# A change to a kernel

A Trainium2 kernel in raw Bass. Each change is traced through the code before it is run; then its result is given, and at the end why.

## The inputs

From the reference program:

~~~python
kernel_name = 'mk_prb_d1_jaxref_r8_8d8976'
~~~

The reference program's inputs, by name, type and shape:

~~~text
L0_attn_x: float32 [16, 256, 128]
L0_attn_Wq: float32 [1024, 128]
L0_attn_Wk: float32 [1024, 128]
L0_attn_Wv: float32 [1024, 128]
L0_attn_Wa: float32 [1024, 128]
L0_attn_ba: float32 [1024]
L0_attn_Wb: float32 [16, 128]
L0_attn_bb: float32 [16]
L0_attn_Wg: float32 [16, 128]
L0_attn_bg: float32 [16]
L0_attn_WaR: float32 [1024, 128]
L0_attn_baR: float32 [1024]
L0_attn_Wo: float32 [128, 1024]
L0_attn_ln_w: float32 [128]
L0_attn_ln_b: float32 [128]
L0_ffn_w1_w: float32 [512, 128]
L0_ffn_w1_s: float32 [512]
L0_ffn_w2_w: float32 [512, 128]
L0_ffn_w2_s: float32 [512]
L0_ffn_h1_w: float32 [512, 512]
L0_ffn_h1_s: float32 [512]
L0_ffn_h2_w: float32 [512, 512]
L0_ffn_h2_s: float32 [512]
L0_ffn_w3_w: float32 [128, 512]
L0_ffn_w3_s: float32 [128]
~~~

## The kernel

This version passes the check below. Parts that the changes do not touch are left out, as marked.

~~~python
import math
from contextlib import ExitStack
import numpy as np
import concourse.bass as bass
from concourse import mybir
F32 = mybir.dt.float32
I32 = mybir.dt.int32
ALU = mybir.AluOpType
ACT = mybir.ActivationFunctionType
AX = mybir.AxisListType
P = 128
B, T, DM = 16, 256, 128
H, DH = 16, 64
DI = H * DH
HID = 512
C = 128
NB = T // C
NBLK = B * NB
PAIRS = H // 2
SUB = 32
NS = C // SUB
MID = SUB // 2 - 1
BASE = 16
BASE_LOG = 4
NJ = C // BASE
LEVELS = 3
CH = 4
EPS = 1e-5
NORM_MIN2 = 1e-24
NORM_SHIFT = 20
EXP_MAX = 180.0
FFN_TOK = 512
GROUPS = B * T // FFN_TOK
K_ID, K_STRICT, K_INCL, K_STRICT2, K_BD, K_NEG = 0, 1, 2, 3, 4, 5
NCONST = K_NEG + LEVELS
ST = ("state", "turn", "solve", "read", "project_out")
LV = ("nx", "zd", "zx")
ORDER = [
    ("solve", (0, 0)), ("products", (0, 0)), ("products", (0, 1)),
    ("read", (0, 0)), ("prep", 1), ("products", (0, 2)),
    ("state", (0, 1)), ("products", (0, 3)), ("products", (1, 0)),
    ("turn", (0, 1)), ("products", (1, 1)), ("prep", 2),
    ("solve", (0, 1)), ("products", (1, 2)), ("products", (1, 3)),
    ("read", (0, 1)), ("nx", (0, 0)), ("nx", (0, 1)), ("prep", 3), ("prep", 35),
    ("turn", (1, 0)), ("zd", (0, 0)), ("zd", (0, 1)),
    ("solve", (1, 0)), ("prep", 4), ("zx", (0, 0)), ("zx", (0, 1)),
    ("read", (1, 0)), ("decay", (0, 0)), ("nx", (1, 0)), ("nx", (1, 1)),
    ("state", (1, 1)), ("decay", (0, 1)), ("zd", (1, 0)), ("zd", (1, 1)),
    ("turn", (1, 1)), ("zx", (1, 0)), ("zx", (1, 1)), ("decay", (1, 0)),
    ("solve", (1, 1)), ("nx", (2, 0)), ("nx", (2, 1)), ("decay", (1, 1)),
    ("read", (1, 1)), ("zd", (2, 0)), ("zd", (2, 1)), ("prep", 5),
    ("project_out", (1, 1)), ("prep", 6),
]
RING = 4
LANE_STEPS = 2 * (BASE - 1) + 2
def constant_tiles():
    r = np.arange(P)[:, None]
    c = np.arange(P)[None, :]
    out = np.zeros((P, NCONST, P), np.float32)
    out[:, K_ID] = r == c
    out[:, K_STRICT] = r < c
# ... lines 62 to 68 left out
def delta_rule_layer(nc, x, win, woT, wbT, wgT, bb, bg, lnw, lnb,
                     w1T, w2T, h1T, h2T, w3T, s1, s2, sh1, sh2, s3, consts, out):
    ctx = ExitStack()
    with ctx:
        def sb(name, cols, dt=F32, rows=P):
            return ctx.enter_context(nc.sbuf_tensor(name, [rows, cols], dt))
        bank = [ctx.enter_context(nc.psum_tensor(f"bank{i}", [P, 512], F32)) for i in range(8)]
        s = {n: ctx.enter_context(nc.semaphore(n)) for n in ("ld_const ld_x ld_ffn ld_small "
# ... lines 77 to 81 left out
                  "lk kq kend kfull a_ps a_sb nt p_ps pm d_ps x_inv z_inv z0_sb zt_ps "
                  "waits_taken z_even pm0 wo_loaded ready n_out n_in x_out x_in x_ps x_sb lane_step beta_sb y_ps g_sb op_ps r_sub r_sb o_sb s_ps s_bd w_ps w_sub wt_ps w_sb r_t_ps out_ps iter_done "
                  "a_seen stored").split()}
        cst = sb("cst", NCONST * P)
# ... lines 86 to 91 left out
        wbg = sb("wbg", 2 * H)
        def ct(i, n=1):
            return cst[:, i * P:(i + n) * P]
        def v3(ap, a):
            return ap.rearrange("p (a c) -> p a c", a=a)
        block = ctx.enter_context(nc.Block())
        with ExitStack() as pa:
            def sa(name, cols):
                return pa.enter_context(nc.sbuf_tensor(name, [P, cols], F32))
# ... lines 101 to 116 left out
        with ExitStack() as pb:
            def sbb(name, cols, rows=P):
                return pb.enter_context(nc.sbuf_tensor(name, [rows, cols], F32))
            def ring(name, n, cols):
                return [sbb(f"{name}{i}", cols) for i in range(n)]
            wt = ring("wt", 2, 5 * P + 2)
# ... lines 123 to 138 left out
            LK = sbb("LK", 2 * NB * NS * C)
# ... lines 140 to 149 left out
            KF = ring("KF", RING, 2 * C)
            QPF = ring("QPF", RING, 3 * C)
            AM = [ring("AS", RING, CH * 3 * C), ring("AR", RING, CH * 2 * C)]
            bt = ring("bt", RING, 2 * CH)
            NT = ring("NT", 2, 2 * CH * C)
            NQ = 2 * CH
# ... lines 156 to 163 left out
            PML = [None] + [sbb(f"PM{l}", NQ * (BASE << l)) for l in range(1, LEVELS)]
            XL = [None] + [sbb(f"X{l}", NQ * (BASE << l)) for l in range(1, LEVELS)]
            Z = ring("Z", 2, NQ * C)
# ... lines 167 to 173 left out
            oA = sbb("oA", T)
        def half(ap, l, odd):
            w = BASE << l
            nb = C // (2 * w)
            if ap.shape[-1] == C:
                return ap.rearrange("p (m e w) -> p m e w", e=2, w=w)[:, :, odd, :]
            return ap.rearrange("p (c m e w) -> p c m e w", m=nb, e=2, w=w)[:, :, :, odd, :]
        def packed(ap, l):
            w = BASE << l
            nb = C // (2 * w)
            if ap.shape[-1] == C // 2:
                return ap.rearrange("p (m w) -> p m w", w=w)
            return ap.rearrange("p (c m w) -> p c m w", m=nb, w=w)
        n_dram = nc.dram_tensor("n_dram", (2, NQ, NJ, BASE, BASE), F32).ap()
        x_dram = nc.dram_tensor("x_dram", (2, 2, NQ, NJ, BASE, BASE), F32).ap()
        LAST = B * PAIRS - 1
        def need(eng, name, value):
            if not isinstance(value, int) or value > 0:
                eng.wait_ge(s[name], value)
        def taken(eng):
            eng.sem_inc(s["waits_taken"], 1)
        def bodies(eng, body):
            for k in range(-3, 1):
                body(k, k % RING)
            with eng.Fori(1, LAST - 2 * RING + 3, RING) as k:
                for u in range(RING):
                    body(k + u, (1 + u) % RING)
            for k in range(LAST - RING + 2, LAST + 1):
                body(k, k % RING)
        def stage(k, d):
            return not isinstance(k, int) or 0 <= k + d <= LAST
        @block.sync
        def _(sp):
            sp.dma_start(xa[:, :].rearrange("p (n m) -> p n m", n=NBLK), x.rearrange("(n p) m -> p n m", p=P)).then_inc(s["ld_x"], 16)
            sp.dma_start(cst[:, :], consts).then_inc(s["ld_const"], 16)
# ... lines 209 to 221 left out
            sp.dma_start(s3b[:, :], s3.partition_broadcast(P)).then_inc(s["ld_ffn"], 16)
            def body(k, u):
                if stage(k, 4) or (isinstance(k, int) and k == -3):
                    for n in ((k + 3, k + 4) if isinstance(k, int) and k == -3 else (k + 4,)):
                        pair = n % PAIRS
                        r = n % 2 if isinstance(n, int) else (u + 4) % 2
                        need(sp, "w_loaded", n * 16)
                        taken(sp)
                        need(sp, "ar_ps", n - 1)
                        taken(sp)
                        need(sp, "nba", n - 1)
                        taken(sp)
                        sp.dma_start(wt[r][:, :], win[bass.ds(pair * P, P), :]).then_inc(s["w_loaded"], 16)
                if stage(k, 1):
                    n = k + 1
                    need(sp, "wo_loaded", n * 16)
                    taken(sp)
                    need(sp, "out_ps", n - 1)
                    taken(sp)
                    sp.dma_start(wo[(u + 1) % 2][:, :], woT[bass.ds((n % PAIRS) * P, P), :]).then_inc(s["wo_loaded"], 16)
                if stage(k, 2):
                    n, r = k + 2, u % 2
                    need(sp, "nt", 2 * n + 2)
                    taken(sp)
                    ntv = NT[r][:, :].rearrange("p (q t) -> p q t", q=NQ)
                    for j in range(NJ):
                        sp.dma_start(n_dram[r, :, j].rearrange("q s t -> s q t"),
                                     ntv[j * BASE:(j + 1) * BASE, :, j * BASE:(j + 1) * BASE]).then_inc(s["n_out"], 16)
                    need(sp, "n_out", (n + 1) * NJ * 16)
                    taken(sp)
                    need(sp, "lane_step", n * LANE_STEPS)
                    taken(sp)
                    sp.dma_start(lane_n[:, :], n_dram[r].rearrange("q j s t -> (q j) (s t)")).then_inc(s["n_in"], 16)
                    need(sp, "lane_step", (n + 1) * LANE_STEPS)
                    taken(sp)
                    sp.dma_start(x_dram[r].rearrange("k q j a b -> (q j) k (a b)"), v3(lane_x[:, :], 2)).then_inc(s["x_out"], 16)
                    need(sp, "x_out", (n + 1) * 16)
                    taken(sp)
                    need(sp, "z_inv", 6 * (n - 1))
                    taken(sp)
                    for j in range(NJ):
                        sp.dma_start(XZ4[r][j * BASE:(j + 1) * BASE, :].rearrange("p (q t) -> p q t", q=2 * NQ)[:, :, j * BASE:(j + 1) * BASE],
                                     x_dram[r, :, :, j].rearrange("k q a b -> a (k q) b")).then_inc(s["x_in"], 16)
# ... lines 265 to 270 left out
        def _(pe):
# ... lines 272 to 317 left out
            def body(k, u):
                for name, arg in ORDER:
                    if name in ST and stage(k, 0):
# ... lines 321 to 348 left out
                        elif name == "read":
                            gs = g[:, step * P:(step + 1) * P]
                            need(pe, "g_sb", n * 4 + step + 1)
                            if b == 0:
                                need(pe, "kend_t", n + 1)
                                pe.matmul(bank[0][:, C:2 * C], kendT[r][:, y * C:(y + 1) * C], gs, start=True, stop=True).then_inc(s["s_ps"], 1)
                            cols = 2 * C if y == 0 else C
                            if step:
                                need(pe, "o_sb", n * 4 + step)
                            else:
                                need(pe, "iter_done", n)
                            if b:
                                pe.matmul(bank[1][:, 0:cols], Sbd[:, y * P:(y + 1) * P], QPF[r][:, 2 * y * C:2 * y * C + cols], start=True, stop=False, skip_group_check=True)
                            for h in range(2):
                                o = ((3 - y) * (h * NB + b) + 1) * C
                                ins = pe.matmul(bank[1][h * DH:(h + 1) * DH, 0:cols], gs[:, h * DH:(h + 1) * DH],
                                                AM[y][r][:, o:o + cols], start=(b == 0), stop=True, skip_group_check=True)
                            ins.then_inc(s["op_ps"], 1)
                        elif name == "project_out":
                            need(pe, "o_sb", n * 4 + 4)
                            need(pe, "wo_loaded", n * 16 + 16)
                            for b in range(NB):
                                ins = pe.matmul(bank[1][:, b * DM:(b + 1) * DM], oA[:, b * C:(b + 1) * C], wo[r2][:, :], start=True, stop=True)
                            ins.then_inc(s["out_ps"], 1)
                    elif name in LV and stage(k, 1):
                        n, r2 = k + 1, (u + 1) % 2
                        l, y = arg
                        w = BASE << l
                        if name == "nx":
                            if l == 0:
                                need(pe, "x_in", (n + 1) * NJ * 16)
                                need(pe, "a_sb", 8 * (n + 2) if stage(k, 2) else 0)
                                need(pe, "pm", 4 * n - 1 + y)
                            else:
                                need(pe, "x_sb", 4 * n + 2 * (l - 1) + y + 1)
                                taken(pe)
                            for c in range(CH):
                                o = (y * CH + c) * C
                                if l == 0:
                                    ins = pe.matmul(packed(bank[4 + y][:, c * C // 2:(c + 1) * C // 2], 0), NT[r2][:, o:o + C],
                                                    half(X4[r2][:, o:o + C], 0, 0), start=True, stop=True)
                                else:
                                    for e in range(0, C, 2 * w):
                                        ins = pe.matmul(bank[4 + y][e + w:e + 2 * w, c * w:(c + 1) * w], NT[r2][e:e + w, o + e + w:o + e + 2 * w],
                                                        XL[l][e:e + w, (y * CH + c) * w:(y * CH + c + 1) * w], start=True, stop=True)
                            ins.then_inc(s["p_ps"], 1)
                        elif name == "zd":
                            if l == 0:
                                need(pe, "pm0", 2 * n + y + 1)
                                need(pe, "z_inv", 6 * (n - 1) + 4 + y + 1)
                            else:
                                need(pe, "pm", 4 * n + 2 * (l - 1) + y + 1)
                                taken(pe)
                            for c in range(CH):
                                o = (y * CH + c) * C
                                if l == 0:
                                    ins = pe.matmul(packed(bank[6 + y][:, c * C // 2:(c + 1) * C // 2], 0), PM0[:, o:o + C],
                                                    half(Z4[r2][:, o:o + C], 0, 1), start=True, stop=True)
                                else:
                                    for e in range(0, C, 2 * w):
                                        ins = pe.matmul(bank[6 + y][e:e + w, c * w:(c + 1) * w], PML[l][e + w:e + 2 * w, (y * CH + c) * w:(y * CH + c + 1) * w],
                                                        Z[r2][e + w:e + 2 * w, o + e + w:o + e + 2 * w], start=True, stop=True)
                            ins.then_inc(s["zt_ps"], 1)
                        elif name == "zx":
                            need(pe, "z_inv", 6 * n + 2 * l + y + 1)
                            if l == 0:
                                need(pe, "z_even", 2 * n + y + 1)
                            taken(pe)
                            for c in range(CH):
                                o = (y * CH + c) * C
                                for e in range(0, C, 4 * w):
                                    ins = pe.matmul(bank[6 + y][e:e + 2 * w, c * 2 * w:(c + 1) * 2 * w], Z[r2][e:e + 2 * w, o + e:o + e + 2 * w],
                                                    ct(K_ID)[e:e + 2 * w, e:e + 2 * w], start=True, stop=True)
                            ins.then_inc(s["x_ps"], 1)
                    elif name == "products" and stage(k, 2):
                        n = k + 2
                        y, c = arg
                        h, b, j = c // NB, c % NB, y * CH + c
                        kinds = 3 - y
                        kqv = kq[:, :].rearrange("p (k n) -> p k n", k=5)
                        if c == 0:
                            need(pe, "lk", n * 4 + 2 * y + 2)
                        if j == 0:
                            need(pe, "kq", n + 1)
                        if j < 2:
                            need(pe, "pm", 4 * (n - 1))
                        else:
                            need(pe, "a_sb", 8 * n + j - 1)
                        for i in range(NS):
                            o = ((y * NB + b) * NS + i) * C
                            ins = pe.matmul(
                                v3(bank[4 + c % 2][:, 0:kinds * C], kinds)[:, :, i * SUB:(i + 1) * SUB],
                                LK[h * DH:(h + 1) * DH, o:o + C],
                                kqv[h * DH:(h + 1) * DH, y:y + 2 * kinds - 1:2, b * C + i * SUB:b * C + (i + 1) * SUB],
                                start=True, stop=True)
                        ins.then_inc(s["a_ps"], 1)
                    elif name == "prep" and stage(k, 3):
                        n, w = k + 3, wt[(u + 3) % 2]
                        xh = xhT[:, bass.ds((n // PAIRS) * T, T)]
                        if arg == 1:
                            need(pe, "w_loaded", (n + 1) * 16)
                            need(pe, "kn", n)
                            pe.matmul(bank[2][:, 0:T], w[:, 0:P], xh, start=True, stop=True)
                            pe.matmul(bank[2][:, T:2 * T], w[:, P:2 * P], xh, start=True, stop=True).then_inc(s["qk_ps"], 1)
# ... lines 453 to 473 left out
        def _(dve):
            chain = [0]
            def link(ins):
                chain[0] += 1
                ins.then_inc(s["dve_link"], 1)
                dve.wait_ge(s["dve_link"], chain[0])
            def n3(t):
                return t[:, :].rearrange("p (n m) -> p n m", n=NBLK)
            def bc(col, n=DM):
                return col.unsqueeze(2).to_broadcast([P, NBLK, n])
            dve.memset(small[:, 0:1], 1.0)
# ... lines 485 to 489 left out
            for i, (src, cen, dst) in enumerate(((xa, xc, xc), (xc, sq, sq))):
# ... lines 491 to 498 left out
                link(dve.tensor_reduce(var, n3(tmp), axis=AX.X, op=ALU.add))
                dve.tensor_scalar(var, var, 1.0 / DM, None, ALU.mult).then_inc(s["stat_ready"], 1)
                dve.wait_ge(s["rstd_sq"], i + 1)
                link(dve.reciprocal(rstd, std))
                dve.tensor_tensor(n3(dst), n3(cen), bc(rstd), ALU.mult).then_inc(s["xn_ready"] if i == 0 else s["norm_done"], 1)
                dve.wait_ge(s["xn_ready"] if i == 0 else s["norm_done"], 1)
            dve.tensor_tensor(acc[:, :], xa[:, :], xc[:, :], ALU.add).then_inc(s["acc_init"], 1)
            dve.wait_ge(s["ld_small"], 16 * 6)
# ... lines 507 to 514 left out
            with dve.Fori(0, GROUPS) as gi:
                for o in range(4):
                    dve.wait_ge(s["silu_sb"], gi * 4 + o + 1)
                    dve.scalar_tensor_tensor(out=hA[:, o * FFN_TOK:(o + 1) * FFN_TOK], in0=bank[2 * (o % 2) + 1][:, :], scalar=sc[:, 4 + o:5 + o],
                                             in1=silu[:, o * FFN_TOK:(o + 1) * FFN_TOK], op0=ALU.mult, op1=ALU.mult).then_inc(s["h1_sb"], 1)
                dve.wait_ge(s["down_ps"], gi + 1)
                dve.tensor_tensor(v3(dn[:, :], 4), v3(bank[0][:, :], 4), s3b[:, :].unsqueeze(1).to_broadcast([P, 4, DM]), ALU.mult).then_inc(s["down_used"], 1)
                dve.wait_ge(s["down_used"], gi + 1)
                av = acc[:, bass.ds(gi * FFN_TOK, FFN_TOK)]
# ... lines 524 to 532 left out
            def body(k, u):
                for name, arg in ORDER:
                    if name in ST and stage(k, 0):
# ... lines 536 to 545 left out
                        elif name == "solve":
# ... lines 547 to 550 left out
                            dve.tensor_tensor(v3(g[:, step * P:(step + 1) * P], 2), v3(bank[0][:, 0:C], 2),
                                              btv.unsqueeze(2).to_broadcast([P, 2, DH]), ALU.mult).then_inc(s["g_sb"], 1)
                        elif name == "read":
                            if b == 0:
                                need(dve, "s_ps", n * 2 + y + 1)
                                dve.tensor_tensor(Sbd[:, y * P:(y + 1) * P], bank[0][:, C:2 * C], ct(K_BD), ALU.mult).then_inc(s["s_bd"], 1)
                            need(dve, "op_ps", n * 4 + step + 1)
                            if y == 0:
# ... lines 559 to 561 left out
                                dve.tensor_scalar(rT[:, b * C:(b + 1) * C], rTs[:, b * C:(b + 1) * C], 1.0, -1.0, ALU.min, ALU.max).then_inc(s["r_sb"], 1)
                            else:
                                dve.tensor_tensor(oA[:, b * C:(b + 1) * C], oS[:, b * C:(b + 1) * C], bank[1][:, 0:C], ALU.add).then_inc(s["o_sb"], 1)
                        elif name == "project_out":
                            need(dve, "out_ps", n + 1)
                            av = acc[:, bass.ds((n // PAIRS) * T, T)]
                            need(dve, "iter_done", n)
                            dve.tensor_tensor(av, av, bank[1][:, 0:T], ALU.add).then_inc(s["iter_done"], 1)
                    elif name in LV and stage(k, 1):
                        n, r2 = k + 1, (u + 1) % 2
                        l, y = arg
                        o = slice(y * CH * C, (y + 1) * CH * C)
                        w = BASE << l
                        if name == "nx" and l == 0:
                            need(dve, "p_ps", 6 * n + y + 1)
                            mask = half(ct(K_NEG), 0, 0).unsqueeze(1).to_broadcast([P, CH, NJ // 2, BASE])
                            dve.tensor_tensor(half(PM0[:, o], 0, 0), packed(bank[4 + y][:, 0:CH * C // 2], 0), mask, ALU.mult).then_inc(s["pm0"], 1)
                        elif name == "zd":
                            need(dve, "zt_ps", 6 * n + 2 * l + y + 1)
                            if l == 0:
                                ins = dve.tensor_tensor(half(Z[r2][:, o], 0, 1), half(Z4[r2][:, o], 0, 1), packed(bank[6 + y][:, 0:CH * C // 2], 0), ALU.add)
                            else:
                                for e in range(0, C, 2 * w):
                                    ins = dve.tensor_copy(v3(Z[r2][e:e + w, o], CH)[:, :, e + w:e + 2 * w], v3(bank[6 + y][e:e + w, 0:CH * w], CH))
                            ins.then_inc(s["z_inv"], 1)
                    elif name == "products" and stage(k, 2):
                        n, r = k + 2, (u + 2) % RING
                        y, c = arg
                        kinds = 3 - y
                        need(dve, "a_ps", n * 8 + y * CH + c + 1)
                        taken(dve)
                        dve.copy_predicated(AM[y][r][:, kinds * c * C:kinds * (c + 1) * C], ct(K_STRICT, kinds).bitcast(I32), bank[4 + c % 2][:, 0:kinds * C]).then_inc(s["a_sb"], 1)
                    elif name == "decay" and stage(k, 3):
                        n = k + 3
                        y, b = arg
                        need(dve, "el", n * 4 + 2 * y + b + 1)
                        o = (y * NB + b) * NS * C
                        dve.tensor_tensor(v3(LK[:, o:o + NS * C], NS), v3(LK[:, o:o + NS * C], NS),
                                          kn[:, b * C:(b + 1) * C].unsqueeze(1).to_broadcast([P, NS, C]), ALU.mult).then_inc(s["lk"], 1)
                    elif name == "prep" and stage(k, 3):
                        n, r = k + 3, (u + 3) % RING
                        if arg == 1:
                            need(dve, "w_loaded", (n + 1) * 16)
                            need(dve, "er_sb", n)
                            dve.tensor_scalar(nba[:, :], wt[(u + 3) % 2][:, 5 * P:], -1.0, None, ALU.mult).then_inc(s["nba"], 1)
                        elif arg == 2:
                            need(dve, "er_sb", n + 1)
                            dve.tensor_scalar(ea[:, :], ea[:, :], EXP_MAX, None, ALU.min).then_inc(s["clamped"], 1)
                            need(dve, "n2_ps", n + 1)
                            dve.tensor_scalar(n2[:, :], bank[2][:, 0:T], NORM_MIN2, None, ALU.max).then_inc(s["n2_clamped"], 1)
                        elif arg == 3:
                            need(dve, "logdecay", n + 1)
                            need(dve, "e_full", n)
                            need(dve, "e_end", n)
                            for j in range(2 * NB):
                                ins = dve.tensor_tensor_scan(cum[:, j * C:(j + 1) * C], ones[:, :], ld[:, j * C:(j + 1) * C], 0.0, ALU.mult, ALU.add)
                            ins.then_inc(s["cum"], 1)
                            need(dve, "cum", n + 1)
                            cv = cum[:, :].rearrange("p (i t) -> p i t", t=SUB)
                            dve.tensor_scalar(nhm[:, :], cv[:, :, MID], -1.0, None, ALU.mult)
                            dve.tensor_scalar(nhe[:, :], cum[:, :].rearrange("p (y t) -> p y t", y=2)[:, :, C - 1], -1.0, None, ALU.mult).then_inc(s["mids"], 1)
                        elif arg == 35:
                            need(dve, "mids", n + 1)
                            need(dve, "e_rel", n)
                            cv = cum[:, :].rearrange("p (i t) -> p i t", t=SUB)
                            dve.tensor_tensor(dmt[:, :].rearrange("p (i t) -> p i t", t=SUB), cv,
                                              nhm[:, :].unsqueeze(2).to_broadcast([P, 2 * NB * NS, SUB]), ALU.add).then_inc(s["dm"], 1)
                            need(dve, "e_fprev", n)
                            dve.tensor_tensor(hprev[:, :], cum[:, C:2 * C], ld[:, C:2 * C], ALU.subtract).then_inc(s["full_sub"], 1)
                            need(dve, "dm", n + 1)
                            need(dve, "e_prev", n)
                            dve.tensor_tensor(dpt[:, :], dmt[:, 0:T], ld[:, 0:T], ALU.subtract).then_inc(s["dp"], 1)
                        elif arg == 4:
                            need(dve, "rn_sb", n + 1)
                            need(dve, "kfull", n)
                            dve.tensor_tensor(kn[:, :], bank[2][:, T:2 * T], rn[:, :], ALU.mult).then_inc(s["kn"], 1)
                            need(dve, "kn", n + 1)
                            need(dve, "a_ps", 8 * n)
                            need(dve, "e_rel", n + 1)
                            dve.tensor_tensor(v3(kq[:, 0:2 * T], 2), v3(erel[:, :], 2), kn[:, :].unsqueeze(1).to_broadcast([P, 2, T]), ALU.mult)
                            dve.tensor_tensor(v3(kq[:, 2 * T:4 * T], 2), v3(erel[:, :], 2), q[:, :].unsqueeze(1).to_broadcast([P, 2, T]), ALU.mult)
                            need(dve, "e_prev", n + 1)
                            dve.tensor_tensor(kq[:, 4 * T:5 * T], eprev[:, :], kn[:, :], ALU.mult).then_inc(s["kq"], 1)
                        elif arg == 5:
                            need(dve, "kT_ps", n)
                            need(dve, "e_end", n + 1)
                            dve.tensor_tensor(v3(kend[:, :], 2), v3(eend[:, :], 2), kn[:, 0:C].unsqueeze(1).to_broadcast([P, 2, C]), ALU.mult).then_inc(s["kend"], 1)
            bodies(dve, body)
        @block.gpsimd
        def _(pool):
            def body(k, u):
                if stage(k, 2):
                    inverse(k, u)
                if stage(k, 3):
                    n, r = k + 3, (u + 3) % RING
                    need(pool, "kn", n + 1)
                    need(pool, "e_full", n + 1)
                    pool.tensor_tensor(v3(KF[r][:, :], 2), v3(efull[:, :], 2), kn[:, C:2 * C].unsqueeze(1).to_broadcast([P, 2, C]), ALU.mult)
                    pool.tensor_tensor(v3(QPF[r][:, :], 3)[:, 0:3:2, :], v3(efull[:, :], 2), q[:, C:2 * C].unsqueeze(1).to_broadcast([P, 2, C]), ALU.mult)
                    need(pool, "e_fprev", n + 1)
                    pool.tensor_tensor(QPF[r][:, C:2 * C], efprev[:, :], kn[:, C:2 * C], ALU.mult).then_inc(s["kfull"], 1)
            def inverse(k, u):
                n, r, r2 = k + 2, (u + 2) % RING, u % 2
                need(pool, "iter_done", n - RING + 1)
                taken(pool)
                pool.tensor_copy(bt[r][:, :], betas[:, bass.ds(n * 2 * CH, 2 * CH)]).then_inc(s["beta_sb"], 1)
                need(pool, "beta_sb", n + 1)
                for y in range(2):
                    need(pool, "a_sb", n * 8 + 4 * y + 4)
                    need(pool, "z_inv", 6 * (n - 1))
                    need(pool, "n_out", n * NJ * 16)
                    pool.tensor_tensor(
                        v3(NT[r2][:, y * CH * C:(y + 1) * CH * C], CH),
                        AM[y][r][:, :].rearrange("p (c k n) -> p c k n", c=CH, k=3 - y)[:, :, 0, :],
                        bt[r][:, y * CH:(y + 1) * CH].unsqueeze(2).to_broadcast([P, CH, C]), ALU.mult).then_inc(s["nt"], 1)
                L = NQ * NJ
                done = n * LANE_STEPS
                need(pool, "x_out", n * 16)
                taken(pool)
                pool.tensor_copy(lane_x[:, 0:BASE * BASE], lane_id[:, :]).then_inc(s["lane_step"], 1)
                need(pool, "n_in", (n + 1) * 16)
                xv = lane_x[:, 0:BASE * BASE].rearrange("p (t j) -> p t j", t=BASE)
                for m in range(BASE - 1):
                    rows = BASE - 1 - m
                    tv = lane_t[:, 0:rows * (m + 1)].rearrange("p (t j) -> p t j", t=rows)
                    need(pool, "lane_step", done + 2 * m + 1)
                    pool.tensor_tensor(tv, lane_n[:, m * BASE + m + 1:(m + 1) * BASE].unsqueeze(2).to_broadcast([L, rows, m + 1]),
                                       xv[:, m, 0:m + 1].unsqueeze(1).to_broadcast([L, rows, m + 1]), ALU.mult).then_inc(s["lane_step"], 1)
                    need(pool, "lane_step", done + 2 * m + 2)
                    pool.tensor_tensor(xv[:, m + 1:, 0:m + 1], xv[:, m + 1:, 0:m + 1], tv, ALU.subtract).then_inc(s["lane_step"], 1)
                need(pool, "lane_step", done + LANE_STEPS - 1)
                taken(pool)
                pool.tensor_copy(lane_x[:, BASE * BASE:].rearrange("p (j t) -> p t j", t=BASE), xv).then_inc(s["lane_step"], 1)
            pool.wait_ge(s["ready"], 1)
            bodies(pool, body)
        @block.scalar
        def _(act):
            def stats(i, src, dst):
                act.wait_ge(s["x_ready"], i + 1)
                act.activation(dst[:, :], src[:, :], ACT.Square).then_inc(s["xc_sq"], 1)
                act.wait_ge(s["stat_ready"], i + 1)
                act.activation(st[:, 2 * NBLK:3 * NBLK], st[:, NBLK:2 * NBLK], ACT.Sqrt, bias=small[:, 2:3]).then_inc(s["rstd_sq"], 1)
# ... lines 704 to 706 left out
            for norm in range(2):
                for gr in range(8):
                    act.wait_ge(s["xnT_ps"], 8 * norm + gr + 1)
                    if norm == 0:
                        act.activation(xnT[:, gr * 512:(gr + 1) * 512], bank[gr][:, :], ACT.Copy).then_inc(s["xnT_sb"], 1)
                    else:
                        act.activation(xhT[:, gr * 512:(gr + 1) * 512], bank[gr][:, :], ACT.Identity, scale=lnp[:, 0:1], bias=lnp[:, 1:2]).then_inc(s["xnT_sb"], 1)
            for n in range(2):
                act.wait_ge(s["bg_add"], n + 1)
# ... lines 716 to 723 left out
            with act.Fori(0, GROUPS) as gi:
                for o in range(4):
                    act.wait_ge(s["up_ps"], gi * 4 + o + 1)
                    act.activation(silu[:, o * FFN_TOK:(o + 1) * FFN_TOK], bank[2 * (o % 2)][:, :], ACT.Silu, scale=sc[:, o:o + 1]).then_inc(s["silu_sb"], 1)
                for o in range(4):
                    act.wait_ge(s["g1_ps"], gi * 4 + o + 1)
                    act.activation(hB[:, o * FFN_TOK:(o + 1) * FFN_TOK], bank[4 + o % 2][:, :], ACT.Gelu, scale=sc[:, 8 + o:9 + o]).then_inc(s["g1_sb"], 1)
                for o in range(4):
                    act.wait_ge(s["g2_ps"], gi * 4 + o + 1)
                    act.activation(hA[:, o * FFN_TOK:(o + 1) * FFN_TOK], bank[6 + o % 2][:, :], ACT.Gelu, scale=sc[:, 12 + o:13 + o]).then_inc(s["g2_sb"], 1)
            act.wait_ge(s["ready"], 1)
            def body(k, u):
                for name, arg in ORDER:
                    if name == "zx" and stage(k, 1):
                        n = k + 1
                        l, y = arg
                        need(act, "x_ps", 4 * n + 2 * l + y + 1)
                        rows, cols = (P, CH * 2 * BASE) if l == 0 else (DH, CH * 4 * BASE)
                        act.activation(XL[l + 1][0:rows, y * cols:(y + 1) * cols], bank[6 + y][0:rows, 0:cols], ACT.Copy).then_inc(s["x_sb"], 1)
                    elif name == "nx" and arg[0] > 0 and stage(k, 1):
                        n = k + 1
                        l, y = arg
                        rows, cols = slice(0 if l < LEVELS - 1 else C // 2, P), CH * (BASE << l)
                        need(act, "p_ps", 6 * n + 2 * l + y + 1)
                        act.activation(PML[l][rows, y * cols:(y + 1) * cols], bank[4 + y][rows, 0:cols], ACT.Copy, scale=-1.0).then_inc(s["pm"], 1)
                    elif name == "nx" and arg[0] == 0 and stage(k, 1):
                        n, r2, y = k + 1, (u + 1) % 2, arg[1]
                        o = slice(y * CH * C, (y + 1) * CH * C)
                        need(act, "x_in", (n + 1) * NJ * 16)
                        need(act, "iter_done", n - 1)
                        act.activation(half(Z[r2][:, o], 0, 0), half(Z4[r2][:, o], 0, 0), ACT.Copy).then_inc(s["z_even"], 1)
                    elif name == "decay" and stage(k, 3):
                        n = k + 3
                        y, b = arg
# ... lines 758 to 761 left out
                            j = (y * NB + b) * NS + i
                            m = SUB * (i + 1)
                            ins = act.activation(LK[:, j * C:j * C + m], cum[:, (y * NB + b) * C:(y * NB + b) * C + m], ACT.Exp, bias=nhm[:, j:j + 1])
                        ins.then_inc(s["el"], 1)
                    elif name == "prep" and stage(k, 3):
                        n, r = k + 3, (u + 3) % RING
                        if arg == 1:
                            need(act, "qk_ps", n + 1)
                            need(act, "kfull", n)
                            act.activation(q[:, :], bank[2][:, 0:T], ACT.Copy)
                            act.activation(ksq[:, :], bank[2][:, T:2 * T], ACT.Square).then_inc(s["k_sq"], 1)
                            need(act, "va_ps", n + 1)
                            need(act, "iter_done", n - RING + 1)
                            act.activation(v[r][:, :], bank[3][:, 0:T], ACT.Copy).then_inc(s["v_sb"], 1)
                            need(act, "nba", n + 1)
                            act.activation(ea[:, 0:T], bank[3][:, T:2 * T], ACT.Exp, scale=-1.0, bias=nba[:, 0:1]).then_inc(s["ea_sb"], 1)
                        elif arg == 2:
                            need(act, "ar_ps", n + 1)
                            act.activation(ea[:, T:2 * T], bank[3][:, 0:T], ACT.Exp, scale=-1.0, bias=nba[:, 1:2]).then_inc(s["er_sb"], 1)
                            need(act, "clamped", n + 1)
                            need(act, "dp", n)
                            act.activation(ld[:, :], ea[:, :], ACT.Ln, bias=small[:, 0:1]).then_inc(s["logdecay"], 1)
                            need(act, "n2_clamped", n + 1)
                            act.activation(n2[:, :], n2[:, :], ACT.Ln, scale=float(2 ** NORM_SHIFT)).then_inc(s["rn_ln"], 1)
                            need(act, "rn_ln", n + 1)
                            act.activation(rn[:, :], n2[:, :], ACT.Exp, scale=-0.5, bias=small[:, 1:2]).then_inc(s["rn_sb"], 1)
                        elif arg == 3:
                            need(act, "vT_ps", n + 1)
                            act.activation(vt[r][:, :], bank[3][:, T:2 * T], ACT.Copy).then_inc(s["vt_sb"], 1)
                            need(act, "dm", n + 1)
                            need(act, "kq", n)
                            act.activation(erel[:, :], dmt[:, :], ACT.Exp, scale=-1.0).then_inc(s["e_rel"], 1)
                            need(act, "dp", n + 1)
                            act.activation(eprev[:, :], dpt[:, :], ACT.Exp, scale=-1.0).then_inc(s["e_prev"], 1)
                        elif arg == 4:
                            pass
                        elif arg == 5:
# ... lines 799 to 801 left out
                            ins.then_inc(s["e_end"], 1)
                            act.activation(v3(efull[:, :], 2), v3(cum[:, :], 2)[:, :, C:2 * C], ACT.Exp, scale=-1.0).then_inc(s["e_full"], 1)
                            need(act, "full_sub", n + 1)
                            act.activation(efprev[:, :], hprev[:, :], ACT.Exp, scale=-1.0).then_inc(s["e_fprev"], 1)
                        elif arg == 6:
                            need(act, "kT_ps", n + 1)
                            act.activation(kendT[r][:, :], bank[3][:, 0:2 * C], ACT.Copy).then_inc(s["kend_t"], 1)
            bodies(act, body)
def kernel(**inputs):
# ... lines 811 to 831 left out
    for name, w in arrays.items():
        w = np.ascontiguousarray(w)
        feed[f"in_{name}"] = w
        args.append(nc.dram_tensor(f"in_{name}", w.shape, _mybir.dt.from_np(w.dtype), kind="ExternalInput").ap())
    out = nc.dram_tensor("out_y", (B * T, DM), F32, kind="ExternalOutput").ap()
# ... lines 837 to 840 left out
~~~

## The check

Each version is built for the chip and then run in the instruction-level simulator with its race detector on. The run must end, and the outputs must be finite and agree with the reference within bounds. A version can fail by a data race, a semaphore race, a deadlock, NaN or inf, wrong values, a read of memory that it has not written, or a refusal by the build. The simulator fills memory that was never written with NaN and refuses most reads of bytes that still belong to an earlier tile.

## Change 1, to the kernel above

~~~diff
--- before.py
+++ after.py
@@ -36,20 +36,20 @@
 ST = ("state", "turn", "solve", "read", "project_out")
 LV = ("nx", "zd", "zx")
 ORDER = [
-    ("solve", (0, 0)), ("products", (0, 0)), ("products", (0, 1)),
-    ("read", (0, 0)), ("prep", 1), ("products", (0, 2)),
-    ("state", (0, 1)), ("products", (0, 3)), ("products", (1, 0)),
-    ("turn", (0, 1)), ("products", (1, 1)), ("prep", 2),
-    ("solve", (0, 1)), ("products", (1, 2)), ("products", (1, 3)),
-    ("read", (0, 1)), ("nx", (0, 0)), ("nx", (0, 1)), ("prep", 3), ("prep", 35),
-    ("turn", (1, 0)), ("zd", (0, 0)), ("zd", (0, 1)),
-    ("solve", (1, 0)), ("prep", 4), ("zx", (0, 0)), ("zx", (0, 1)),
-    ("read", (1, 0)), ("decay", (0, 0)), ("nx", (1, 0)), ("nx", (1, 1)),
-    ("state", (1, 1)), ("decay", (0, 1)), ("zd", (1, 0)), ("zd", (1, 1)),
-    ("turn", (1, 1)), ("zx", (1, 0)), ("zx", (1, 1)), ("decay", (1, 0)),
-    ("solve", (1, 1)), ("nx", (2, 0)), ("nx", (2, 1)), ("decay", (1, 1)),
-    ("read", (1, 1)), ("zd", (2, 0)), ("zd", (2, 1)), ("prep", 5),
-    ("project_out", (1, 1)), ("prep", 6),
+    ("solve", (0, 0)), ("prep", 1), ("products", (0, 0)),
+    ("read", (0, 0)), ("products", (0, 1)), ("prep", 2),
+    ("state", (0, 1)), ("products", (0, 2)),
+    ("turn", (0, 1)), ("products", (0, 3)), ("products", (1, 0)),
+    ("solve", (0, 1)), ("products", (1, 1)),
+    ("read", (0, 1)), ("prep", 3), ("products", (1, 2)),
+    ("turn", (1, 0)), ("products", (1, 3)), ("nx", (0, 0)),
+    ("solve", (1, 0)), ("prep", 35), ("nx", (0, 1)), ("prep", 5), ("zd", (0, 0)),
+    ("read", (1, 0)), ("zd", (0, 1)), ("prep", 4), ("zx", (0, 0)), ("zx", (0, 1)),
+    ("state", (1, 1)), ("nx", (1, 0)), ("nx", (1, 1)), ("decay", (0, 0)),
+    ("turn", (1, 1)), ("zd", (1, 0)), ("zd", (1, 1)), ("decay", (0, 1)),
+    ("solve", (1, 1)), ("prep", 6), ("zx", (1, 0)), ("zx", (1, 1)), ("decay", (1, 0)),
+    ("read", (1, 1)), ("nx", (2, 0)), ("nx", (2, 1)), ("decay", (1, 1)),
+    ("project_out", (1, 1)), ("zd", (2, 0)), ("zd", (2, 1)),
 ]
 RING = 4
 LANE_STEPS = 2 * (BASE - 1) + 2
@@ -377,25 +377,23 @@
                         if name == "nx":
                             if l == 0:
                                 need(pe, "x_in", (n + 1) * NJ * 16)
-                                need(pe, "a_sb", 8 * (n + 2) if stage(k, 2) else 0)
-                                need(pe, "pm", 4 * n - 1 + y)
+                                need(pe, "z_inv", 6 * n - 1 + y)
                             else:
                                 need(pe, "x_sb", 4 * n + 2 * (l - 1) + y + 1)
                                 taken(pe)
                             for c in range(CH):
                                 o = (y * CH + c) * C
                                 if l == 0:
-                                    ins = pe.matmul(packed(bank[4 + y][:, c * C // 2:(c + 1) * C // 2], 0), NT[r2][:, o:o + C],
+                                    ins = pe.matmul(packed(bank[6 + y][:, c * C // 2:(c + 1) * C // 2], 0), NT[r2][:, o:o + C],
                                                     half(X4[r2][:, o:o + C], 0, 0), start=True, stop=True)
                                 else:
                                     for e in range(0, C, 2 * w):
-                                        ins = pe.matmul(bank[4 + y][e + w:e + 2 * w, c * w:(c + 1) * w], NT[r2][e:e + w, o + e + w:o + e + 2 * w],
+                                        ins = pe.matmul(bank[6 + y][e + w:e + 2 * w, c * w:(c + 1) * w], NT[r2][e:e + w, o + e + w:o + e + 2 * w],
                                                         XL[l][e:e + w, (y * CH + c) * w:(y * CH + c + 1) * w], start=True, stop=True)
                             ins.then_inc(s["p_ps"], 1)
                         elif name == "zd":
                             if l == 0:
                                 need(pe, "pm0", 2 * n + y + 1)
-                                need(pe, "z_inv", 6 * (n - 1) + 4 + y + 1)
                             else:
                                 need(pe, "pm", 4 * n + 2 * (l - 1) + y + 1)
                                 taken(pe)
@@ -430,10 +428,7 @@
                             need(pe, "lk", n * 4 + 2 * y + 2)
                         if j == 0:
                             need(pe, "kq", n + 1)
-                        if j < 2:
-                            need(pe, "pm", 4 * (n - 1))
-                        else:
-                            need(pe, "a_sb", 8 * n + j - 1)
+                        need(pe, "a_sb", 8 * n + j - 1)
                         for i in range(NS):
                             o = ((y * NB + b) * NS + i) * C
                             ins = pe.matmul(
@@ -575,7 +570,7 @@
                         if name == "nx" and l == 0:
                             need(dve, "p_ps", 6 * n + y + 1)
                             mask = half(ct(K_NEG), 0, 0).unsqueeze(1).to_broadcast([P, CH, NJ // 2, BASE])
-                            dve.tensor_tensor(half(PM0[:, o], 0, 0), packed(bank[4 + y][:, 0:CH * C // 2], 0), mask, ALU.mult).then_inc(s["pm0"], 1)
+                            dve.tensor_tensor(half(PM0[:, o], 0, 0), packed(bank[6 + y][:, 0:CH * C // 2], 0), mask, ALU.mult).then_inc(s["pm0"], 1)
                         elif name == "zd":
                             need(dve, "zt_ps", 6 * n + 2 * l + y + 1)
                             if l == 0:
@@ -617,6 +612,9 @@
                                 ins = dve.tensor_tensor_scan(cum[:, j * C:(j + 1) * C], ones[:, :], ld[:, j * C:(j + 1) * C], 0.0, ALU.mult, ALU.add)
                             ins.then_inc(s["cum"], 1)
                             need(dve, "cum", n + 1)
+                            need(dve, "rn_sb", n + 1)
+                            need(dve, "kfull", n)
+                            dve.tensor_tensor(kn[:, :], bank[2][:, T:2 * T], rn[:, :], ALU.mult).then_inc(s["kn"], 1)
                             cv = cum[:, :].rearrange("p (i t) -> p i t", t=SUB)
                             dve.tensor_scalar(nhm[:, :], cv[:, :, MID], -1.0, None, ALU.mult)
                             dve.tensor_scalar(nhe[:, :], cum[:, :].rearrange("p (y t) -> p y t", y=2)[:, :, C - 1], -1.0, None, ALU.mult).then_inc(s["mids"], 1)
@@ -632,9 +630,6 @@
                             need(dve, "e_prev", n)
                             dve.tensor_tensor(dpt[:, :], dmt[:, 0:T], ld[:, 0:T], ALU.subtract).then_inc(s["dp"], 1)
                         elif arg == 4:
-                            need(dve, "rn_sb", n + 1)
-                            need(dve, "kfull", n)
-                            dve.tensor_tensor(kn[:, :], bank[2][:, T:2 * T], rn[:, :], ALU.mult).then_inc(s["kn"], 1)
                             need(dve, "kn", n + 1)
                             need(dve, "a_ps", 8 * n)
                             need(dve, "e_rel", n + 1)
@@ -651,7 +646,7 @@
         def _(pool):
             def body(k, u):
                 if stage(k, 2):
-                    inverse(k, u)
+                    scale_rows(k + 2, (u + 2) % RING, u % 2)
                 if stage(k, 3):
                     n, r = k + 3, (u + 3) % RING
                     need(pool, "kn", n + 1)
@@ -660,8 +655,9 @@
                     pool.tensor_tensor(v3(QPF[r][:, :], 3)[:, 0:3:2, :], v3(efull[:, :], 2), q[:, C:2 * C].unsqueeze(1).to_broadcast([P, 2, C]), ALU.mult)
                     need(pool, "e_fprev", n + 1)
                     pool.tensor_tensor(QPF[r][:, C:2 * C], efprev[:, :], kn[:, C:2 * C], ALU.mult).then_inc(s["kfull"], 1)
-            def inverse(k, u):
-                n, r, r2 = k + 2, (u + 2) % RING, u % 2
+                if stage(k, 2):
+                    small_inverses(k + 2)
+            def scale_rows(n, r, r2):
                 need(pool, "iter_done", n - RING + 1)
                 taken(pool)
                 pool.tensor_copy(bt[r][:, :], betas[:, bass.ds(n * 2 * CH, 2 * CH)]).then_inc(s["beta_sb"], 1)
@@ -674,6 +670,7 @@
                         v3(NT[r2][:, y * CH * C:(y + 1) * CH * C], CH),
                         AM[y][r][:, :].rearrange("p (c k n) -> p c k n", c=CH, k=3 - y)[:, :, 0, :],
                         bt[r][:, y * CH:(y + 1) * CH].unsqueeze(2).to_broadcast([P, CH, C]), ALU.mult).then_inc(s["nt"], 1)
+            def small_inverses(n):
                 L = NQ * NJ
                 done = n * LANE_STEPS
                 need(pool, "x_out", n * 16)
@@ -731,6 +728,7 @@
                 for o in range(4):
                     act.wait_ge(s["g2_ps"], gi * 4 + o + 1)
                     act.activation(hA[:, o * FFN_TOK:(o + 1) * FFN_TOK], bank[6 + o % 2][:, :], ACT.Gelu, scale=sc[:, 12 + o:13 + o]).then_inc(s["g2_sb"], 1)
+            act.preload_act_table_set("natural_log_exp_and_others")
             act.wait_ge(s["ready"], 1)
             def body(k, u):
                 for name, arg in ORDER:
@@ -745,7 +743,7 @@
                         l, y = arg
                         rows, cols = slice(0 if l < LEVELS - 1 else C // 2, P), CH * (BASE << l)
                         need(act, "p_ps", 6 * n + 2 * l + y + 1)
-                        act.activation(PML[l][rows, y * cols:(y + 1) * cols], bank[4 + y][rows, 0:cols], ACT.Copy, scale=-1.0).then_inc(s["pm"], 1)
+                        act.activation(PML[l][rows, y * cols:(y + 1) * cols], bank[6 + y][rows, 0:cols], ACT.Copy, scale=-1.0).then_inc(s["pm"], 1)
                     elif name == "nx" and arg[0] == 0 and stage(k, 1):
                         n, r2, y = k + 1, (u + 1) % 2, arg[1]
                         o = slice(y * CH * C, (y + 1) * CH * C)
@@ -768,6 +766,7 @@
                         if arg == 1:
                             need(act, "qk_ps", n + 1)
                             need(act, "kfull", n)
+                            need(act, "kq", n)
                             act.activation(q[:, :], bank[2][:, 0:T], ACT.Copy)
                             act.activation(ksq[:, :], bank[2][:, T:2 * T], ACT.Square).then_inc(s["k_sq"], 1)
                             need(act, "va_ps", n + 1)
~~~

### Trace

1. Hunks, in order.
 - ORDER: the ST sequence keeps its order. The preps become 1, 2, 3, 35, 5, 4, 6, and prep 5 now precedes prep 4 and all decays.
 - PE `nx`: output moves from banks 4/5 to 6/7. The l=0 waits `a_sb` and `pm` become `z_inv >= 6n-1+y`.
 - PE `zd` l=0: its `z_inv` wait is dropped.
 - PE `products`: every j waits `a_sb >= 8n+j-1`; the `pm` wait goes.
 - DVE `pm0`: reads bank 6+y.
 - DVE preps: the `kn` write and its waits `rn_sb`, `kfull` move from prep 4 to prep 3.
 - Pool: `inverse` is split into `scale_rows`, the KF/QPF work, then `small_inverses`.
 - ACT: a table preload is added, PML reads bank 6+y, and prep 1 gains a wait `kq >= n`.

2. Left out: PE prep tails, parts of state, turn and solve, and the start of ACT decay and prep 5. The verdict rests on the printed lines.

3. Banks 4/5 now hold only products among the printed body users. Product j of pair n uses bank 4+j%2, so product j-2 must be evacuated. `a_sb` reaches 8n+j-1 when products 0..j-2 of pair n are copied. For n=5: j=0 waits 39, which is j=6 of pair 4 (bank 4); j=1 waits 40, which is j=7 (bank 5); j=7 waits 46, which is j=5. For n=0 the values -1 and 0 are skipped by `need`, with nothing to free but FFN data that ACT has left behind. The removed `pm` wait guarded `nx` data no longer there.

4. Banks 6/7. `z_inv` rises six times a pair: zd(0,0), (0,1), (1,0), (1,1), (2,0), (2,1). nx(0,y) waits 6n-1+y; for n=3 that is 17 and 18, exactly zd(2,0) and zd(2,1) of pair 2 read out. The dropped `zd` wait, 6(n-1)+4+y+1, is the same number, so it has moved earlier. For n=0 it is skipped.

5. Could two uses inside a pair collide in bank 6+y? nx0 is freed by `pm0 >= 2n+y+1` before zd0. zd0 is freed by `z_inv >= 6n+y+1` before zx0, and zx0 by `x_sb >= 4n+y+1` before nx1. nx1 is freed by `pm >= 4n+y+1` before zd1, zd1 by `z_inv >= 6n+2+y+1` before zx1, then `x_sb`, `pm` and `z_inv` serve level 2. The new ORDER keeps (l,0) before (l,1), so every count still names its own event.

6. Does ACT read unwritten PSUM through PML? For l=1 it reads rows 0:128, columns 0:128, while nx1 writes rows 32:64 and 96:128. Rows 0:32 and 64:96 hold zx0 output (w=16, e=0 and 64), columns 0:128. They are finite and ordered. For l=2 rows 64:128, columns 0:256 are all written. zx0's other rows hold zd0 data; zx1 reads only rows 0:64, which it wrote.

7. NT after the lost `a_sb` wait: nx needs `x_in`, which SP issues after `nt >= 2n+2`. Pool's rewrite of NT[n%2] still waits `z_inv >= 6(n-1)`, all of pair n-2.

8. `kn` in prep 3. Its inputs: rn by `rn_sb >= n+1`; bank 2's k half was written in prep 1, before the n2 chain that `rn_sb` follows. Old readers of `kn`: pool is closed by `kfull >= n`; kend, kq and decay of the previous pair ran earlier on DVE and are closed by DVE's `a_ps` wait in products (1, 0), since PE issues that product only after `lk >= 4(n-1)+4`, which the last decay raises. PE overwrites bank 2 only after `kn >= n`.

9. Prep 5 now reads `kn` on DVE before prep 4's `need(dve, "kn", n + 1)`. The Trainium skill's VectorE page warns that a same-engine read-after-write needs a semaphore, so is this one bare? Between them, `nhe` increments `mids` after `kn` in the strict FIFO queue, and prep 35 begins with `need(dve, "mids", n + 1)`. Prep 5 then also waits `e_end >= n+1`. Closed.

10. Did `e_full`/`e_end` formerly imply that the decays had finished reading `cum` and `nhm`? Now prep 5 precedes decay on ACT. DVE's own decay waits `el >= n*4+2y+b+1` for all four, before the next body's scan and `nhm`. That closes it without `e_full`.

11. `q`: kq's second product reads it on DVE, and prep 4 is now after prep 5, so `kfull` alone would not cover it; ACT prep 1's new `kq >= n` does. `erel` and `eprev` already wait `kq >= n`. `efull` and `efprev` are covered by prep 1's `kfull >= n`. `eend` against the previous kend is covered too: kend precedes kq on DVE.

12. KF/QPF slots: pair k+3 overwrites pair k-1. An earlier `kn` might release pool too soon, yet prep 3 of body k follows DVE's project_out of pair k-1, which waited `out_ps`; PE matmuls complete in order, so all reads of the slot are finished.

13. Deadlock on the reorder. ACT stalls in prep 3 on `dm` from DVE prep 35. In between DVE runs products (1,2), (1,3), turn, solve(1,0) and pm0; the printed waits among these name PE or earlier work, and PE's nx(0,0) needs `x_in` of pair k+1 and `z_inv`. ACT's z_even comes later but is needed only by zx0. DVE prep 5 waits ACT prep 5, whose printed needs are `full_sub` (prep 35, already issued) after nx's z_even, which needs `x_in` and `iter_done >= k`. No cycle.

14. Pool body k: scale_rows(k+2), KF(k+3) on `kn` and `e_full` of body k, then small_inverses(k+2). Body k's matrix work needs `x_in` of k+1 only, made in pool body k-1. SP's `nt` wait is met before KF. First trip k=-3: only KF(0). k=-2: scale_rows(0), KF(1), small_inverses(0). Last trips: KF stops at LAST-3, products at LAST-2, LV at LAST-1, both sides by the same `stage`. small_inverses uses n, L, done and the lane buffers only, so no name is lost; LANE_STEPS counts are unchanged.

15. Prep 1 now precedes products. PE waits `kn >= n` and `w_loaded`; ACT waits `kq >= n` from body k-1 and `iter_done >= k`, also body k-1. DVE prep 1 waits `er_sb >= n`. All come earlier. Bank 3's release is in the left-out lines.

16. Preload: the Trainium skill's ScalarE page names `natural_log_exp_and_others` as holding exp and ln, with cheap functions in every set. The loop uses Exp, Ln, Copy and Square. The builder's method is not shown; residual risk only.

17. Weighing: no fault follows from the printed lines. The riskiest new access is prep 5's read of `kn`, closed by `need(dve, "mids", n + 1)`; next is the reuse of bank 6+y, closed by `z_inv >= 6n-1+y`. The forecast is a pass, with doubt left for the unseen PE prep waits and the preload call.

Verdict before the run: it passes the check (chance of passing: 83 in 100).

### Result

The version passed the check.

## Why change 1 passed

A near version failed with a data race:

~~~text
RaceCondition: Single-core race (core 0)
WRITE(q) without proper synchronization with prior op READ(q) which is DVE instruction #100, but this WRITE is only synchronized with DVE instructions through #98.
Prior Instruction I-3065 : DVE TensorTensor out=[dt.float32@kq_set+512:[[1280, 128], [1, 512]]] in=[dt.float32@erel_set:[[512, 128], [1, 512]], dt.float32@q_set:[[256, 128], [0, 2], [1, 256]]] op=AluOpType.mult 
Current Instruction I-5549 : ACT Activation wait:S[kfull]>=1 out=[dt.float32@q_set:[[256, 128], [1, 256]]] in=[dt.float32@bank2_set:[[512, 128], [1, 256]], 0, 1, 0] func=ActivationFunctionType.Copy 
  F
~~~

From that version to this one:

~~~diff
--- before.py
+++ after.py
@@ -767,4 +767,5 @@
                             need(act, "qk_ps", n + 1)
                             need(act, "kfull", n)
+                            need(act, "kq", n)
                             act.activation(q[:, :], bank[2][:, 0:T], ACT.Copy)
                             act.activation(ksq[:, :], bank[2][:, T:2 * T], ACT.Square).then_inc(s["k_sq"], 1)
~~~

The weakest place is `q`. ACT prep 1 rewrites it for each pair, while DVE's second `kq` product reads it in prep 4. Formerly prep 4 preceded prep 5, so `kend` followed all three `kq` products on DVE. ACT prep 6's `need(act, "kT_ps", n + 1)` therefore likely covered that read through PE's use of `kend`; the PE lines that would show it are left out. The new ORDER puts `kend` before `kq`, and that cover goes. A second cover, visible in the printed lines, goes too: PE's `need(pe, "kq", n + 1)` in `products` (0, 0) formerly came before prep 1, so ACT's `qk_ps` wait followed the previous pair's `kq` products; now prep 1 comes first. `kfull` does not replace it: pool waits for `kn`, `e_full` and `e_fprev`, none of which follows the `kq` products.

The near version shows exactly this. The message names both sides: DVE #100 (I-3065), writing `kq_set+512` from `erel_set` and `q_set`, and the ACT write of `q_set` (I-5549) behind `S[kfull]>=1`. DVE was synchronized only through #98, likely `kend`, with the first two `kq` products next.

The one differing line, `need(act, "kq", n)`, closes it. `kq` is incremented by the third product, after the reader of `q` on DVE's queue, which the Trainium skill's PSUM page calls strict FIFO. The deciding rule, from the message, is that a write must be synchronized with the prior read by another engine.

The trace in hindsight. Step 11 decided it: it named `q`, said `kfull` alone would not cover DVE's read once prep 4 follows prep 5, and cited the new `kq >= n` wait. The near version's message bears that out. Step 17 ranked other accesses as riskiest, `kn` in prep 5 and banks 6/7, though `q` was the one shown to break.

The reason in step 11 is incomplete: it names only the swap of preps 4 and 5, and not the move of prep 1 ahead of `products` (0, 0), which took away the cover through `qk_ps`.

Steps 13 and 15 were bounded by left-out lines, in ACT prep 5 and the PE prep tails; step 16 left the preload call open. The pass settles these doubts for the simulator: no cycle, no bank race, and a preload the build accepts. The chip was not run.

To carry over. When a reorder moves a reader on one engine behind the instruction whose chain used to release its buffer, or moves the writer's chain ahead of a wait that used to cover the read, recheck the writer's waits: here each reader of `q`, on pool and on DVE, needs a semaphore raised after its own read.
